# Gated cross-attention with RMS norm in split float32r products

A Trainium2 kernel in raw Bass, and a series of changes to it. Each change is traced through the code, then its result is given.

The kernel handles 32 batches of 112 rows in four groups of eight, each group also cut into seven tiles of 128 rows for the gate, context and norm. Every operand of a matrix product is split into a rounded high part and a low remainder, and each product sums high-by-high, high-by-low and low-by-high matmuls in one PSUM bank. The scalar engine writes high parts, exponentials, tanh and squares; the vector and GpSimd engines write low parts, the vector engine does the row arithmetic and GpSimd the inverse root of the norm; the sync engine loads and stores. Per batch the tensor engine runs scores, a transpose of the probabilities, the attend product and a transpose of its result, with query, gate and context work between them. Counting semaphores order the engines against each other, and a two-slot or four-slot buffer or a shared bank is reused only behind a count that covers its last reader.

## The inputs

The reference program's inputs, by name, type and shape:

~~~text
x: float32 [32, 112, 512]
ctx_1024: float32 [32, 375, 256]
L0_xattn_W_mem: float32 [512, 256]
L0_xattn_W_gate: float32 [512, 1024]
L0_xattn_b_gate: float32 [512]
L0_xattn_norm_w: float32 [512]
~~~

## The kernel

This version passes the check below.

~~~python
from contextlib import ExitStack
import concourse.bass as bass
from concourse import mybir
F32 = mybir.dt.float32
F32R = mybir.dt.float32r
ACT = mybir.ActivationFunctionType
ALU = mybir.AluOpType
AX = mybir.AxisListType
P = 128
BATCHES, ROWS, D = 32, 112, 512
KEYS, E = 375, 256
EPS = 1e-6
GROUP = 8
GROUPS = BATCHES // GROUP
COLS = GROUP * ROWS
TILES = COLS // P
DC, EC = D // P, E // P
KC = -(-KEYS // P)
KPAD = KC * P
KEVEN = KEYS + KEYS % 2
MEMT, MEM = EC * KEVEN, KC * E
UNITS = [(0, 256), (256, 320), (576, 320)]
PIECES = len(UNITS) * EC
WARM_UP = 8
SPLIT_AT = (4, 6, 7)
ALL = slice(0, D)
HALVES = [slice(0, D // 2), slice(D // 2, D)]
X_SLOTS = 4
def unit_of(batch):
    end = (batch + 1) * ROWS
    return next(u for u, (c, n) in enumerate(UNITS) if end <= c + n)
def last_tile_of(unit):
    c, n = UNITS[unit]
    return (c + n - 1) // P
LAST_SLOT = (TILES - 1) % 2
def x_slot_use(g, t):
    slot = t % X_SLOTS
    a_group = len(range(slot, TILES, X_SLOTS))
    return a_group * g + t // X_SLOTS + 1
def y_slot_use(g, t):
    a_group = len(range(t % 2, TILES, 2))
    return a_group * g + t // 2
def build_gated_cross_attention(nc, x_d, xT_d, mems_d, first_d, wmT_d, wgT_d, b_d, nw_d, out_d):
    ctx = ExitStack()
    with ctx:
        def sb(name, shape, dt=F32):
            return ctx.enter_context(nc.sbuf_tensor(name, shape, dt))
        def pb(name, shape):
            return ctx.enter_context(nc.psum_tensor(name, shape, F32))
        def sem(name):
            return ctx.enter_context(nc.semaphore(name))
        ident = sb("ident", [P, P])
        first_raw = sb("first_raw", [P, DC // 2 * (E + UNITS[0][1])])
        wm_hi, wm_lo = (sb(f"wm_{s}", [P, DC, E], F32R) for s in ("hi", "lo"))
        wmT_hi, wmT_lo = (sb(f"wmT_{s}", [P, EC, D], F32R) for s in ("hi", "lo"))
        wgx_hi, wgx_lo = (sb(f"wgx_{s}", [P, DC, D], F32R) for s in ("hi", "lo"))
        wga_hi, wga_lo = (sb(f"wga_{s}", [P, EC, D], F32R) for s in ("hi", "lo"))
        wgc_hi, wgc_lo = (sb(f"wgc_{s}", [P, DC, D], F32R) for s in ("hi", "lo"))
        zeros = sb("zeros", [P, D], mybir.dt.bfloat16)
        b_gate = sb("b_gate", [P, D])
        norm_w = sb("norm_w", [P, D])
        xT_raw = sb("xT_raw", [P, DC * COLS])
        xT_hi, xT_lo = (sb(f"xT_{s}", [P, DC, COLS], F32R) for s in ("hi", "lo"))
        qT_hi, qT_lo = (sb(f"qT_{s}", [P, EC, COLS], F32R) for s in ("hi", "lo"))
        amT_hi, amT_lo = (sb(f"amT_{s}", [P, EC, COLS], F32R) for s in ("hi", "lo"))
        mems_raw = sb("mems_raw", [P, 2, MEMT + MEM])
        memT_hi, memT_lo = (sb(f"memT_{s}", [P, 2, EC, KEVEN], F32R) for s in ("hi", "lo"))
        mem_hi, mem_lo = (sb(f"mem_{s}", [P, 2, KC, E], F32R) for s in ("hi", "lo"))
        probs = sb("probs", [ROWS, 2, KPAD])
        pT_hi, pT_lo = (sb(f"pT_{s}", [P, 2, KC, ROWS], F32R) for s in ("hi", "lo"))
        am = sb("am", [ROWS, E])
        x_rows = sb("x_rows", [P, X_SLOTS, D])
        work = sb("work", [P, 8, D])
        z, h, y = work[:, 0:2], work[:, 2:4], work[:, 4:6]
        u, squares = work[:, 6], work[:, 7]
        top = sb("top", [ROWS, 2])
        shift = sb("shift", [ROWS, 2])
        total = sb("total", [ROWS, 2])
        share = sb("share", [ROWS, 2])
        meansq = sb("meansq", [P, 4])
        guarded = sb("guarded", [P, 4])
        rstd = sb("rstd", [P, 2])
        minus_half = sb("minus_half", [P, 1])
        eps = sb("eps", [P, 1])
        def raw_of(unit, first=0, end=DC):
            c, n = UNITS[unit]
            flat = xT_raw[:, DC * c + first * n:DC * c + end * n]
            return flat.rearrange("p (i n) -> p i n", n=n)
        memT_raw = mems_raw[:, :, 0:MEMT].rearrange("p s (c n) -> p s c n", c=EC)
        mem_raw = mems_raw[:, :, MEMT:MEMT + MEM].rearrange("p s (c n) -> p s c n", c=KC)
        firsts = [first_raw[:], work[:, 4:6].rearrange("p s d -> p (s d)")]
        wm_halves = [a[:, 0:DC // 2 * E].rearrange("p (i e) -> p i e", e=E) for a in firsts]
        x0_halves = [a[:, DC // 2 * E:].rearrange("p (i n) -> p i n", i=DC // 2) for a in firsts]
        wmT_raw = first_raw[:].rearrange("p (c d) -> p c d", c=EC)
        wgc_raw = work[:, 0:DC]
        wgx_raw = x_rows
        q_ps = [pb(f"q_ps{i}", [P, D]) for i in range(2)]
        score_ps = pb("score_ps", [P, D])
        pT_ps = pb("pT_ps", [P, D])
        am_bank = pb("am_bank", [P, D])
        ctx_ps = pb("ctx_ps", [P, D])
        gate_ps = [pb(f"gate_ps{i}", [P, D]) for i in range(2)]
        wga_ps = [gate_ps[1], ctx_ps]
        first_ps = [pT_ps, am_bank]
        late_ps = [ctx_ps, gate_ps[LAST_SLOT - 1]]
        scores = score_ps[0:ROWS, 0:KEVEN]
        probsT = pT_ps[:, 0:KC * ROWS].rearrange("p (c n) -> p c n", c=KC)
        am_ps = am_bank[0:ROWS, 0:E]
        amT_ps = am_bank[:, E:E + EC * ROWS].rearrange("p (c n) -> p c n", c=EC)
        wmT_loaded, vectors_loaded = sem("wmT_loaded"), sem("vectors_loaded")
        first_loaded, wgx_loaded, wgc_loaded = sem("first_loaded"), sem("wgx_loaded"), sem("wgc_loaded")
        x0_hi_ready, x0_lo_ready = sem("x0_hi_ready"), sem("x0_lo_ready")
        x1_hi_ready, x1_lo_ready = sem("x1_hi_ready"), sem("x1_lo_ready")
        wgc_hi_ready, wgc_lo_ready = sem("wgc_hi_ready"), sem("wgc_lo_ready")
        zeros_ready = sem("zeros_ready")
        wm_hi_ready, wm_lo_ready = sem("wm_hi_ready"), sem("wm_lo_ready")
        wgx_hi_ready, wgx_lo_ready = sem("wgx_hi_ready"), sem("wgx_lo_ready")
        wmT_hi_ready, wmT_lo_ready = sem("wmT_hi_ready"), sem("wmT_lo_ready")
        wga_done, wga_hi_ready, wga_lo_ready = sem("wga_done"), sem("wga_hi_ready"), sem("wga_lo_ready")
        blank_ready, ident_ready, padding_ready = sem("blank_ready"), sem("ident_ready"), sem("padding_ready")
        constants_ready = sem("constants_ready")
        xT_loaded = [sem(f"xT_loaded{i}") for i in range(len(UNITS))]
        mems_loaded = [sem(f"mems_loaded{i}") for i in range(2)]
        x_loaded = [sem(f"x_loaded{i}") for i in range(X_SLOTS)]
        y_stored = [sem(f"y_stored{i}") for i in range(2)]
        xT_hi_ready, xT_lo_ready = sem("xT_hi_ready"), sem("xT_lo_ready")
        memT_hi_ready, memT_lo_ready = sem("memT_hi_ready"), sem("memT_lo_ready")
        mem_hi_ready, mem_lo_ready = sem("mem_hi_ready"), sem("mem_lo_ready")
        q_done, q_hi_ready, q_lo_ready = sem("q_done"), sem("q_hi_ready"), sem("q_lo_ready")
        scores_done, top_ready, shift_ready = sem("scores_done"), sem("top_ready"), sem("shift_ready")
        probs_ready, share_ready = sem("probs_ready"), sem("share_ready")
        pT_done, pT_hi_ready, pT_lo_ready = sem("pT_done"), sem("pT_hi_ready"), sem("pT_lo_ready")
        am_done, am_ready = sem("am_done"), sem("am_ready")
        amT_done, amT_hi_ready, amT_lo_ready = sem("amT_done"), sem("amT_hi_ready"), sem("amT_lo_ready")
        gate_x_done, gate_done, ctx_done = sem("gate_x_done"), sem("gate_done"), sem("ctx_done")
        z_ready, tanh_ready, u_ready, h_ready = sem("z_ready"), sem("tanh_ready"), sem("u_ready"), sem("h_ready")
        meansq_ready, guarded_ready, rstd_ready = sem("meansq_ready"), sem("guarded_ready"), sem("rstd_ready")
        y_ready = sem("y_ready")
        block = ctx.enter_context(nc.Block())
        @block.sync
        def _(sp):
            def load_xT(g, unit):
                c, n = UNITS[unit]
                sp.dma_start(xT_raw[:, DC * c:DC * (c + n)],
                             xT_d[g, :, DC * c:DC * (c + n)]).then_inc(xT_loaded[unit], 16)
            def load_memory(batch, slot):
                sp.dma_start(mems_raw[:, slot], mems_d[batch]).then_inc(mems_loaded[slot], 16)
            def load_memory_after(n, slot):
                sp.wait_ge(memT_lo_ready, n + 1)
                sp.wait_ge(mem_lo_ready, n + 1)
                load_memory(n + 2, slot)
            def load_x(tile, slot):
                sp.dma_start(x_rows[:, slot], x_d[tile]).then_inc(x_loaded[slot], 16)
            sp.dma_start(firsts[0], first_d[:, 0]).then_inc(first_loaded, 16)
            sp.dma_start(firsts[1], first_d[:, 1]).then_inc(xT_loaded[0], 16)
            load_xT(0, 1)
            sp.dma_start(wgc_raw, wgT_d[:, DC:2 * DC]).then_inc(wgc_loaded, 16)
            load_memory(0, 0)
            sp.dma_start(wgx_raw[:], wgT_d[:, 0:DC]).then_inc(wgx_loaded, 16)
            load_xT(0, 2)
            load_memory(1, 1)
            sp.wait_ge(wm_hi_ready, 2)
            sp.wait_ge(wm_lo_ready, 2)
            sp.wait_ge(x0_hi_ready, 1)
            sp.wait_ge(x0_lo_ready, 1)
            sp.wait_ge(xT_hi_ready, 1)
            sp.wait_ge(xT_lo_ready, 1)
            sp.dma_start(wmT_raw, wmT_d).then_inc(wmT_loaded, 16)
            load_memory_after(0, 0)
            sp.dma_start(b_gate[:], b_d.partition_broadcast(P)).then_inc(vectors_loaded, 16)
            sp.dma_start(norm_w[:], nw_d.partition_broadcast(P)).then_inc(vectors_loaded, 16)
            for slot in range(2):
                sp.sem_inc(y_stored[slot], 16)
            sp.wait_ge(wgx_lo_ready, DC)
            for t in range(X_SLOTS):
                load_x(t, t)
            def finish(g, t, last):
                sp.wait_ge(h_ready, TILES * g + t + 1)
                if t + X_SLOTS < TILES:
                    load_x(TILES * g + t + X_SLOTS, t % X_SLOTS)
                elif not last:
                    load_x(TILES * (g + 1) + t % X_SLOTS, t % X_SLOTS)
                sp.wait_ge(y_ready, TILES * g + t + 1)
                sp.dma_start(out_d[TILES * g + t], y[:, t % 2]).then_inc(y_stored[t % 2], 16)
            def group(g, last):
                for b in range(GROUP):
                    if not last or b + 3 < GROUP:
                        load_memory_after(GROUP * g + b + 1, (b + 1) % 2)
                    if not last and b in (1, 3, 5):
                        unit = b // 2
                        sp.wait_ge(xT_lo_ready, len(UNITS) * g + unit + 1)
                        load_xT(g + 1, unit)
                    if b >= 3:
                        finish(g, b - 3, last)
                finish(g, TILES - 2, last)
                if not last:
                    finish(g, TILES - 1, last)
            group(0, False)
            with sp.Fori(1, GROUPS - 1) as g:
                group(g, False)
            group(GROUPS - 1, True)
            for i, cols in enumerate(HALVES):
                sp.wait_ge(y_ready, TILES * GROUPS + i)
                sp.dma_start(out_d[TILES * GROUPS - 1][:, cols], y[:, LAST_SLOT, cols]).then_inc(y_stored[LAST_SLOT], 16)
            for slot in range(2):
                sp.wait_ge(y_stored[slot], 16 * (1 + y_slot_use(GROUPS, slot) + (slot == LAST_SLOT)))
        @block.tensor
        def _(pe):
            def product(out, lefts, rights, first=True, last=True):
                n = 3 * len(lefts)
                i = 0
                for (l_hi, l_lo), (r_hi, r_lo) in zip(lefts, rights):
                    for left, right in ((l_hi, r_hi), (l_hi, r_lo), (l_lo, r_hi)):
                        mm = pe.matmul(out, left, right, start=first and i == 0, stop=last and i == n - 1)
                        i += 1
                return mm
            WHOLE, OPEN, CLOSE = (0, 4), (0, 2), (2, 4)
            def chunks_of(part, n):
                return range(part[0] * n // 4, part[1] * n // 4)
            def q_piece(g, unit, half, part=WHOLE):
                n = EC * unit + half
                if half == 0 and part[0] == 0:
                    pe.wait_ge(xT_hi_ready, len(UNITS) * g + unit + 1)
                    pe.wait_ge(xT_lo_ready, len(UNITS) * g + unit + 1)
                if n >= 2 and part[0] == 0:
                    pe.wait_ge(q_lo_ready, PIECES * g + n - 1)
                c, w = UNITS[unit]
                es = slice(half * P, (half + 1) * P)
                mm = product(q_ps[n % 2][:, 0:w],
                             [(wm_hi[:, i, es], wm_lo[:, i, es]) for i in chunks_of(part, DC)],
                             [(xT_hi[:, i, c:c + w], xT_lo[:, i, c:c + w]) for i in chunks_of(part, DC)], part[0] == 0, part[1] == 4)
                if part[1] == 4:
                    mm.then_inc(q_done, 1)
            def score(g, b):
                pe.wait_ge(q_lo_ready, PIECES * g + EC * (unit_of(b) + 1))
                pe.wait_ge(memT_hi_ready, GROUP * g + b + 1)
                pe.wait_ge(memT_lo_ready, GROUP * g + b + 1)
                cols = slice(b * ROWS, (b + 1) * ROWS)
                product(scores,
                        [(qT_hi[:, c, cols], qT_lo[:, c, cols]) for c in range(EC)],
                        [(memT_hi[:, b % 2, c], memT_lo[:, b % 2, c]) for c in range(EC)]).then_inc(scores_done, 1)
            def probs_turn(g, b):
                pe.wait_ge(probs_ready, GROUP * g + b + 1)
                for c in range(KC):
                    mm = pe.transpose(probsT[:, c], probs[:, b % 2, c * P:(c + 1) * P], ident[0:ROWS, 0:ROWS])
                mm.then_inc(pT_done, 1)
            def attend(g, b):
                pe.wait_ge(pT_lo_ready, GROUP * g + b + 1)
                pe.wait_ge(mem_hi_ready, GROUP * g + b + 1)
                pe.wait_ge(mem_lo_ready, GROUP * g + b + 1)
                if b > 0:
                    pe.wait_ge(amT_lo_ready, GROUP * g + b)
                product(am_ps,
                        [(pT_hi[:, b % 2, c], pT_lo[:, b % 2, c]) for c in range(KC)],
                        [(mem_hi[:, b % 2, c], mem_lo[:, b % 2, c]) for c in range(KC)]).then_inc(am_done, 1)
            def am_turn(g, b):
                pe.wait_ge(am_ready, GROUP * g + b + 1)
                for c in range(EC):
                    mm = pe.transpose(amT_ps[:, c], am[:, c * P:(c + 1) * P], ident[0:ROWS, 0:ROWS])
                mm.then_inc(amT_done, 1)
            def gate_x(g, t, part=WHOLE):
                pe.wait_ge(wgx_lo_ready, part[1] * DC // 4)
                if t == 1:
                    pe.wait_ge(wga_lo_ready, 1)
                if t >= 2 and part[0] == 0:
                    pe.wait_ge(z_ready, TILES * g + t - 1)
                cols = slice(t * P, (t + 1) * P)
                mm = product(gate_ps[t % 2][:],
                             [(xT_hi[:, i, cols], xT_lo[:, i, cols]) for i in chunks_of(part, DC)],
                             [(wgx_hi[:, i], wgx_lo[:, i]) for i in chunks_of(part, DC)], part[0] == 0, False)
                if part[1] == 4:
                    mm.then_inc(gate_x_done, 1)
            def am_columns(t, part=WHOLE):
                cols = slice(t * P, (t + 1) * P)
                return [(amT_hi[:, c, cols], amT_lo[:, c, cols]) for c in chunks_of(part, EC)]
            def gate_am(g, t):
                pe.wait_ge(wga_lo_ready, EC)
                pe.wait_ge(amT_lo_ready, GROUP * g + t + 2)
                product(gate_ps[t % 2][:], am_columns(t),
                        [(wga_hi[:, c], wga_lo[:, c]) for c in range(EC)], first=False).then_inc(gate_done, 1)
            def context(g, t, part=WHOLE, cols=ALL, bank=ctx_ps):
                pe.wait_ge(wmT_lo_ready, EC)
                if t > 0 and part[0] == 0:
                    pe.wait_ge(u_ready, TILES * g + t)
                mm = product(bank[:, cols], am_columns(t, part),
                             [(wmT_hi[:, c, cols], wmT_lo[:, c, cols]) for c in chunks_of(part, EC)],
                             part[0] == 0, part[1] == 4)
                if part[1] == 4:
                    mm.then_inc(ctx_done, 1)
            def fillers(g, b, last):
                if b == 0:
                    return ([(q_piece, 1, 1)], [(gate_x, 0, OPEN)], [(q_piece, 2, 0, OPEN)])
                if b == 1:
                    return ([(q_piece, 2, 0, CLOSE), (gate_x, 0, CLOSE)], [(gate_x, 1, OPEN)], [(q_piece, 2, 1, OPEN)])
                if b == GROUP - 1 and last:
                    return ([(gate_x, b - 1, (0, 3))], [(gate_am, b - 2)], [(context, b - 2, OPEN)])
                gates = [(q_piece, 2, 1, CLOSE), (gate_x, 1, CLOSE)] if b == 2 else [(gate_x, b - 1)]
                return (gates, [(gate_am, b - 2)], [(context, b - 2)])
            def group(g, last, first=False):
                for b in range(GROUP):
                    after_scores, after_probs, after_am = fillers(g, b, last)
                    if first and b == 0:
                        after_scores = []
                    if b > 0:
                        score(g, b)
                    for what, *which in after_scores:
                        what(g, *which)
                    probs_turn(g, b)
                    for what, *which in after_probs:
                        what(g, *which)
                    attend(g, b)
                    for what, *which in after_am:
                        what(g, *which)
                    am_turn(g, b)
                if last:
                    context(g, TILES - 2, CLOSE)
                    gate_x(g, TILES - 1, (3, 4))
                    gate_am(g, TILES - 1)
                    for cols, bank in zip(HALVES, late_ps):
                        context(g, TILES - 1, cols=cols, bank=bank)
                else:
                    q_piece(g + 1, 0, 0)
                    gate_am(g, TILES - 1)
                    context(g, TILES - 1)
                    q_piece(g + 1, 0, 1)
                    q_piece(g + 1, 1, 0)
                    score(g + 1, 0)
            def warm_up(products):
                for _ in range(products):
                    pe.matmul(score_ps[:], zeros[:, 0:P], zeros[:], start=True, stop=True)
            def q_kind(bank, unit, half, chunks, left, right):
                c, n = UNITS[unit]
                for i in chunks:
                    mm = pe.matmul(bank[:, 0:n], left[:, i, half * P:(half + 1) * P], right[:, i, c:c + n],
                                   start=left is wm_hi and right is xT_hi and i == 0,
                                   stop=right is xT_lo and i == DC - 1)
                if right is xT_lo and chunks[-1] == DC - 1:
                    mm.then_inc(q_done, 1)
            def first_q(chunks, left, right):
                for half in range(EC):
                    q_kind(first_ps[half], 0, half, chunks, left, right)
            def wga_chunk(i):
                pe.wait_ge(wgc_hi_ready, i + 1)
                pe.wait_ge(wgc_lo_ready, i + 1)
                for c in range(EC):
                    es = slice(c * P, (c + 1) * P)
                    mm = product(wga_ps[c][:], [(wm_hi[:, i, es], wm_lo[:, i, es])], [(wgc_hi[:, i], wgc_lo[:, i])],
                                 i == 0, i == DC - 1)
                    if i == DC - 1:
                        mm.then_inc(wga_done, 1)
            pe.wait_ge(zeros_ready, 1)
            warm_up(WARM_UP)
            opening, closing = chunks_of(OPEN, DC), chunks_of(CLOSE, DC)
            pe.wait_ge(wm_hi_ready, 1)
            pe.wait_ge(x0_hi_ready, 1)
            first_q(opening, wm_hi, xT_hi)
            pe.wait_ge(wm_lo_ready, 1)
            first_q(opening, wm_lo, xT_hi)
            pe.wait_ge(x0_lo_ready, 1)
            first_q(opening, wm_hi, xT_lo)
            pe.wait_ge(wm_hi_ready, 2)
            pe.wait_ge(xT_hi_ready, 1)
            first_q(closing, wm_hi, xT_hi)
            pe.wait_ge(wm_lo_ready, 2)
            first_q(closing, wm_lo, xT_hi)
            pe.wait_ge(xT_lo_ready, 1)
            first_q(closing, wm_hi, xT_lo)
            pe.wait_ge(x1_hi_ready, 1)
            q_kind(q_ps[0], 1, 0, opening, wm_hi, xT_hi)
            q_kind(q_ps[0], 1, 0, opening, wm_lo, xT_hi)
            pe.wait_ge(x1_lo_ready, 1)
            q_kind(q_ps[0], 1, 0, opening, wm_hi, xT_lo)
            pe.wait_ge(xT_hi_ready, 2)
            q_kind(q_ps[0], 1, 0, closing, wm_hi, xT_hi)
            q_kind(q_ps[0], 1, 0, closing, wm_lo, xT_hi)
            pe.wait_ge(xT_lo_ready, 2)
            q_kind(q_ps[0], 1, 0, closing, wm_hi, xT_lo)
            q_piece(0, 1, 1)
            wga_chunk(0)
            wga_chunk(1)
            score(0, 0)
            wga_chunk(2)
            wga_chunk(3)
            pe.wait_ge(ident_ready, 1)
            group(0, False, True)
            with pe.Fori(1, GROUPS - 1) as g:
                group(g, False)
            group(GROUPS - 1, True)
        @block.scalar
        def _(act):
            def high(out, in_):
                return act.activation(out, in_, ACT.Copy)
            def split_xT(g, unit):
                c, n = UNITS[unit]
                act.wait_ge(xT_loaded[unit], 16 * (g + 1))
                high(xT_hi[:, :, c:c + n], raw_of(unit)).then_inc(xT_hi_ready, 1)
            def split_memT(g, b):
                act.wait_ge(mems_loaded[b % 2], 16 * (GROUP // 2 * g + b // 2 + 1))
                high(memT_hi[:, b % 2], memT_raw[:, b % 2]).then_inc(memT_hi_ready, 1)
            def split_mem(g, b):
                act.wait_ge(mems_loaded[b % 2], 16 * (GROUP // 2 * g + b // 2 + 1))
                high(mem_hi[:, b % 2], mem_raw[:, b % 2]).then_inc(mem_hi_ready, 1)
            def q_high(g, unit, half, banks=q_ps):
                c, w = UNITS[unit]
                n = EC * unit + half
                act.wait_ge(q_done, PIECES * g + n + 1)
                high(qT_hi[:, half, c:c + w], banks[n % 2][:, 0:w]).then_inc(q_hi_ready, 1)
            def exponentials(g, b):
                act.wait_ge(shift_ready, GROUP * g + b + 1)
                act.activation(probs[:, b % 2, 0:KEYS], scores[:, 0:KEYS], ACT.Exp,
                               bias=shift[:, b % 2:b % 2 + 1], scale=D ** -0.5,
                               accum_out=total[:, b % 2:b % 2 + 1]).then_inc(probs_ready, 1)
            def square(g, t, cols=ALL, i=0):
                slot = t % 2 if cols == ALL else 2 + i
                act.wait_ge(h_ready, TILES * g + t + 1 + i)
                act.activation(squares[:, cols], h[:, t % 2, cols], ACT.Square, scale=D ** -0.5,
                               accum_out=meansq[:, slot:slot + 1]).then_inc(meansq_ready, 1)
            def tanh(g, t, cols=ALL, i=0):
                act.wait_ge(z_ready, TILES * g + t + 1 + i)
                act.activation(z[:, t % 2, cols], z[:, t % 2, cols], ACT.Tanh, scale=0.5).then_inc(tanh_ready, 1)
            half = DC // 2
            c, n = UNITS[0]
            act.wait_ge(first_loaded, 16)
            high(wm_hi[:, 0:half], wm_halves[0]).then_inc(wm_hi_ready, 1)
            high(xT_hi[:, 0:half, c:c + n], x0_halves[0]).then_inc(x0_hi_ready, 1)
            act.wait_ge(xT_loaded[0], 16)
            high(wm_hi[:, half:DC], wm_halves[1]).then_inc(wm_hi_ready, 1)
            high(xT_hi[:, half:DC, c:c + n], x0_halves[1]).then_inc(xT_hi_ready, 1)
            def wga_high(c):
                act.wait_ge(wga_done, c + 1)
                high(wga_hi[:, c], wga_ps[c][:]).then_inc(wga_hi_ready, 1)
            def wgx_high(i):
                act.wait_ge(wgx_loaded, 16)
                high(wgx_hi[:, i], wgx_raw[:, i]).then_inc(wgx_hi_ready, 1)
            def wgc_high(i):
                act.wait_ge(wgc_loaded, 16)
                high(wgc_hi[:, i], wgc_raw[:, i]).then_inc(wgc_hi_ready, 1)
            def wmT_high(c):
                act.wait_ge(wmT_loaded, 16)
                high(wmT_hi[:, c], wmT_raw[:, c]).then_inc(wmT_hi_ready, 1)
            c, n = UNITS[1]
            act.wait_ge(xT_loaded[1], 16)
            high(xT_hi[:, 0:half, c:c + n], raw_of(1, 0, half)).then_inc(x1_hi_ready, 1)
            high(xT_hi[:, half:DC, c:c + n], raw_of(1, half, DC)).then_inc(xT_hi_ready, 1)
            q_high(0, 0, 0, first_ps)
            q_high(0, 0, 1, first_ps)
            wgc_high(0)
            wgc_high(1)
            q_high(0, 1, 0)
            split_memT(0, 0)
            q_high(0, 1, 1)
            wgc_high(2)
            wgc_high(3)
            split_mem(0, 0)
            wgx_high(0)
            wgx_high(1)
            split_xT(0, 2)
            act.wait_ge(padding_ready, 1)
            exponentials(0, 0)
            split_memT(0, 1)
            def group(g, last, first=False):
                for b in range(GROUP):
                    ahead = not last or b + 1 < GROUP
                    after = (g, b + 1) if b + 1 < GROUP else (g + 1, 0)
                    if first and b == 1:
                        wga_high(0)
                    elif b > 0 and ahead:
                        split_memT(*after)
                    if b > 0:
                        exponentials(g, b)
                    if first and b == 1:
                        wga_high(1)
                    elif b > 0 and ahead:
                        split_mem(*after)
                    if b >= 3:
                        square(g, b - 3)
                    if b in (1, 2) and not (first and b == 1):
                        q_high(g, 2, b - 1)
                    act.wait_ge(pT_done, GROUP * g + b + 1)
                    high(pT_hi[:, b % 2], probsT).then_inc(pT_hi_ready, 1)
                    if first and b == 1:
                        split_memT(*after)
                        q_high(g, 2, 0)
                        wmT_high(0)
                    if b == 0:
                        if not first:
                            split_memT(*after)
                            q_high(g, 1, 1)
                        else:
                            wgx_high(2)
                            wgx_high(3)
                        split_mem(*after)
                    if not last and b in SPLIT_AT:
                        unit = SPLIT_AT.index(b)
                        act.wait_ge(gate_x_done, TILES * g + last_tile_of(unit) + 1)
                        split_xT(g + 1, unit)
                    act.wait_ge(share_ready, GROUP * g + b + 1)
                    act.wait_ge(am_done, GROUP * g + b + 1)
                    act.activation(am[:], am_ps, ACT.Copy,
                                   scale=share[:, b % 2:b % 2 + 1]).then_inc(am_ready, 1)
                    if b >= 2:
                        tanh(g, b - 2)
                    act.wait_ge(amT_done, GROUP * g + b + 1)
                    high(amT_hi[:, :, b * ROWS:(b + 1) * ROWS], amT_ps).then_inc(amT_hi_ready, 1)
                    if first and b == 1:
                        wmT_high(1)
                        split_mem(*after)
                square(g, TILES - 2)
                if last:
                    for i, cols in enumerate(HALVES):
                        tanh(g, TILES - 1, cols, i)
                    for i, cols in enumerate(HALVES):
                        square(g, TILES - 1, cols, i)
                else:
                    q_high(g + 1, 0, 0)
                    tanh(g, TILES - 1)
                    q_high(g + 1, 0, 1)
                    square(g, TILES - 1)
                    q_high(g + 1, 1, 0)
                    exponentials(g + 1, 0)
            group(0, False, first=True)
            with act.Fori(1, GROUPS - 1) as g:
                group(g, False)
            group(GROUPS - 1, True)
        @block.vector
        def _(dve):
            def low(out, in_, high):
                return dve.tensor_tensor(out, in_, high.bitcast(F32), ALU.subtract)
            def q_low(g, unit, half, banks=q_ps):
                c, w = UNITS[unit]
                n = EC * unit + half
                dve.wait_ge(q_hi_ready, PIECES * g + n + 1)
                low(qT_lo[:, half, c:c + w], banks[n % 2][:, 0:w],
                    qT_hi[:, half, c:c + w]).then_inc(q_lo_ready, 1)
            def maximum(g, b):
                s = slice(b % 2, b % 2 + 1)
                dve.wait_ge(scores_done, GROUP * g + b + 1)
                dve.tensor_reduce(top[:, s], scores[:, 0:KEYS], AX.X, ALU.max).then_inc(top_ready, 1)
                dve.wait_ge(top_ready, GROUP * g + b + 1)
                dve.tensor_scalar(shift[:, s], top[:, s], -D ** -0.5, None, ALU.mult).then_inc(shift_ready, 1)
            def shares(g, b):
                s = slice(b % 2, b % 2 + 1)
                dve.wait_ge(probs_ready, GROUP * g + b + 1)
                dve.reciprocal(share[:, s], total[:, s]).then_inc(share_ready, 1)
            def pT_low(g, b):
                dve.wait_ge(pT_hi_ready, GROUP * g + b + 1)
                low(pT_lo[:, b % 2], probsT, pT_hi[:, b % 2]).then_inc(pT_lo_ready, 1)
            def amT_low(g, b):
                cols = slice(b * ROWS, (b + 1) * ROWS)
                dve.wait_ge(amT_hi_ready, GROUP * g + b + 1)
                low(amT_lo[:, :, cols], amT_ps, amT_hi[:, :, cols]).then_inc(amT_lo_ready, 1)
            def add_bias(g, t, cols=ALL):
                dve.wait_ge(vectors_loaded, 32)
                dve.wait_ge(gate_done, TILES * g + t + 1)
                dve.tensor_tensor(z[:, t % 2, cols], gate_ps[t % 2][:, cols], b_gate[:, cols], ALU.add).then_inc(z_ready, 1)
            def gate_context(g, t, cols=ALL, i=0, bank=ctx_ps):
                dve.wait_ge(tanh_ready, TILES * g + t + 1 + i)
                dve.wait_ge(ctx_done, TILES * g + t + 1 + i)
                dve.scalar_tensor_tensor(out=u[:, cols], in0=z[:, t % 2, cols], scalar=1.0, in1=bank[:, cols],
                                         op0=ALU.add, op1=ALU.mult).then_inc(u_ready, 1)
            def fuse(g, t, cols=ALL, i=0):
                dve.wait_ge(x_loaded[t % X_SLOTS], 16 * x_slot_use(g, t))
                dve.wait_ge(u_ready, TILES * g + t + 1 + i)
                dve.scalar_tensor_tensor(out=h[:, t % 2, cols], in0=u[:, cols], scalar=0.5,
                                         in1=x_rows[:, t % X_SLOTS, cols],
                                         op0=ALU.mult, op1=ALU.add).then_inc(h_ready, 1)
            def norm(g, t, cols=ALL):
                dve.wait_ge(rstd_ready, TILES * g + t + 1)
                dve.wait_ge(y_stored[t % 2], 16 * (y_slot_use(g, t) + 1))
                dve.scalar_tensor_tensor(out=y[:, t % 2, cols], in0=h[:, t % 2, cols],
                                         scalar=rstd[:, t % 2:t % 2 + 1], in1=norm_w[:, cols], op0=ALU.mult, op1=ALU.mult).then_inc(y_ready, 1)
            dve.memset(zeros[:], 0.0).then_inc(zeros_ready, 1)
            dve.memset(probs[:, :, KEYS:KPAD], 0.0).then_inc(padding_ready, 1)
            dve.memset(minus_half[:], -0.5).then_inc(constants_ready, 1)
            dve.memset(eps[:], EPS).then_inc(constants_ready, 1)
            half = DC // 2
            c, n = UNITS[0]
            dve.wait_ge(wm_hi_ready, 1)
            low(wm_lo[:, 0:half], wm_halves[0], wm_hi[:, 0:half]).then_inc(wm_lo_ready, 1)
            dve.wait_ge(x0_hi_ready, 1)
            low(xT_lo[:, 0:half, c:c + n], x0_halves[0], xT_hi[:, 0:half, c:c + n]).then_inc(x0_lo_ready, 1)
            dve.wait_ge(wm_hi_ready, 2)
            low(wm_lo[:, half:DC], wm_halves[1], wm_hi[:, half:DC]).then_inc(wm_lo_ready, 1)
            dve.wait_ge(xT_hi_ready, 1)
            low(xT_lo[:, half:DC, c:c + n], x0_halves[1], xT_hi[:, half:DC, c:c + n]).then_inc(xT_lo_ready, 1)
            def wgc_low(i):
                dve.wait_ge(wgc_hi_ready, i + 1)
                low(wgc_lo[:, i], wgc_raw[:, i], wgc_hi[:, i]).then_inc(wgc_lo_ready, 1)
            def wmT_low(c):
                dve.wait_ge(wmT_hi_ready, c + 1)
                low(wmT_lo[:, c], wmT_raw[:, c], wmT_hi[:, c]).then_inc(wmT_lo_ready, 1)
            def wga_low(c):
                dve.wait_ge(wga_hi_ready, c + 1)
                low(wga_lo[:, c], wga_ps[c][:], wga_hi[:, c]).then_inc(wga_lo_ready, 1)
            def wgx_low(i):
                dve.wait_ge(wgx_hi_ready, i + 1)
                low(wgx_lo[:, i], wgx_raw[:, i], wgx_hi[:, i]).then_inc(wgx_lo_ready, 1)
            def memT_low(b):
                dve.wait_ge(memT_hi_ready, b + 1)
                low(memT_lo[:, b], memT_raw[:, b], memT_hi[:, b]).then_inc(memT_lo_ready, 1)
            def mem_low(b):
                dve.wait_ge(mem_hi_ready, b + 1)
                low(mem_lo[:, b], mem_raw[:, b], mem_hi[:, b]).then_inc(mem_lo_ready, 1)
            c, n = UNITS[1]
            dve.wait_ge(x1_hi_ready, 1)
            low(xT_lo[:, 0:half, c:c + n], raw_of(1, 0, half), xT_hi[:, 0:half, c:c + n]).then_inc(x1_lo_ready, 1)
            dve.wait_ge(xT_hi_ready, 2)
            low(xT_lo[:, half:DC, c:c + n], raw_of(1, half, DC), xT_hi[:, half:DC, c:c + n]).then_inc(xT_lo_ready, 1)
            q_low(0, 0, 0, first_ps)
            q_low(0, 0, 1, first_ps)
            wgc_low(0)
            wgc_low(1)
            q_low(0, 1, 0)
            memT_low(0)
            q_low(0, 1, 1)
            wgc_low(2)
            wgc_low(3)
            mem_low(0)
            maximum(0, 0)
            wgx_low(0)
            wgx_low(1)
            c, n = UNITS[2]
            dve.wait_ge(xT_hi_ready, 3)
            low(xT_lo[:, :, c:c + n], raw_of(2), xT_hi[:, :, c:c + n]).then_inc(xT_lo_ready, 1)
            def group(g, last, first=False):
                for b in range(GROUP):
                    if b >= 3:
                        gate_context(g, b - 3)
                    if b >= 1:
                        amT_low(g, b - 1)
                    if b > 0:
                        maximum(g, b)
                    if first and b == 1:
                        wga_low(0)
                        mem_low(1)
                        wga_low(1)
                    if first and b == 2:
                        wmT_low(1)
                    if b >= 3:
                        fuse(g, b - 3)
                    shares(g, b)
                    pT_low(g, b)
                    if b == 0 and not first:
                        q_low(g, 1, 1)
                    if first and b == 0:
                        memT_low(1)
                        wgx_low(2)
                        wgx_low(3)
                    if b in (1, 2):
                        q_low(g, 2, b - 1)
                    if first and b == 1:
                        wmT_low(0)
                    if b >= 2:
                        add_bias(g, b - 2)
                    if b >= 3:
                        norm(g, b - 3)
                amT_low(g, GROUP - 1)
                gate_context(g, TILES - 2)
                fuse(g, TILES - 2)
                if last:
                    for cols in HALVES:
                        add_bias(g, TILES - 1, cols)
                    for i, cols in enumerate(HALVES):
                        gate_context(g, TILES - 1, cols, i, late_ps[i])
                    for i, cols in enumerate(HALVES):
                        fuse(g, TILES - 1, cols, i)
                    norm(g, TILES - 2)
                    for cols in HALVES:
                        norm(g, TILES - 1, cols)
                else:
                    q_low(g + 1, 0, 0)
                    add_bias(g, TILES - 1)
                    norm(g, TILES - 2)
                    gate_context(g, TILES - 1)
                    q_low(g + 1, 0, 1)
                    fuse(g, TILES - 1)
                    maximum(g + 1, 0)
                    q_low(g + 1, 1, 0)
                    norm(g, TILES - 1)
            group(0, False, first=True)
            with dve.Fori(1, GROUPS - 1) as g:
                group(g, False)
            group(GROUPS - 1, True)
        @block.gpsimd
        def _(pool):
            def low(out, in_, high):
                return pool.tensor_tensor(out, in_, high.bitcast(F32), ALU.subtract)
            def split_xT(g, unit):
                c, n = UNITS[unit]
                pool.wait_ge(xT_hi_ready, len(UNITS) * g + unit + 1)
                low(xT_lo[:, :, c:c + n], raw_of(unit), xT_hi[:, :, c:c + n]).then_inc(xT_lo_ready, 1)
            def split_memT(g, b):
                pool.wait_ge(memT_hi_ready, GROUP * g + b + 1)
                low(memT_lo[:, b % 2], memT_raw[:, b % 2], memT_hi[:, b % 2]).then_inc(memT_lo_ready, 1)
            def split_mem(g, b):
                pool.wait_ge(mem_hi_ready, GROUP * g + b + 1)
                low(mem_lo[:, b % 2], mem_raw[:, b % 2], mem_hi[:, b % 2]).then_inc(mem_lo_ready, 1)
            def inverse_rms(g, t):
                s = slice(t % 2, t % 2 + 1)
                pool.wait_ge(meansq_ready, TILES * g + t + 1)
                pool.tensor_tensor(guarded[:, s], meansq[:, s], eps[:], ALU.add).then_inc(guarded_ready, 1)
                pool.wait_ge(guarded_ready, TILES * g + t + 1)
                pool.tensor_tensor(rstd[:, s], guarded[:, s], minus_half[:], ALU.pow).then_inc(rstd_ready, 1)
            pool.memset(ident[:], 0.0).then_inc(blank_ready, 1)
            pool.wait_ge(blank_ready, 1)
            pool.affine_select(out=ident[:], in_=ident[:], compare_op=ALU.not_equal, fill=1.0, base=0,
                               pattern=[[-1, P]], channel_multiplier=1).then_inc(ident_ready, 1)
            pool.wait_ge(constants_ready, 2)
            def group(g, last, first=False):
                for b in range(GROUP):
                    ahead = (not last or b + 1 < GROUP) and not (first and b == 0)
                    if first and b == 1:
                        pool.wait_ge(memT_lo_ready, 2)
                        pool.wait_ge(mem_lo_ready, 2)
                    after = (g, b + 1) if b + 1 < GROUP else (g + 1, 0)
                    if ahead:
                        split_memT(*after)
                    if b >= 3:
                        inverse_rms(g, b - 3)
                    if ahead:
                        split_mem(*after)
                    if not last and b in SPLIT_AT:
                        split_xT(g + 1, SPLIT_AT.index(b))
                inverse_rms(g, TILES - 2)
                if not last:
                    inverse_rms(g, TILES - 1)
            group(0, False, first=True)
            with pool.Fori(1, GROUPS - 1) as g:
                group(g, False)
            group(GROUPS - 1, True)
            a, b = slice(2, 3), slice(3, 4)
            n = TILES * GROUPS
            pool.wait_ge(meansq_ready, n)
            pool.tensor_tensor(guarded[:, a], meansq[:, a], eps[:], ALU.add).then_inc(guarded_ready, 1)
            pool.wait_ge(guarded_ready, n)
            pool.wait_ge(meansq_ready, n + 1)
            pool.tensor_tensor(guarded[:, b], guarded[:, a], meansq[:, b], ALU.add).then_inc(guarded_ready, 1)
            pool.wait_ge(guarded_ready, n + 1)
            pool.tensor_tensor(rstd[:, LAST_SLOT:LAST_SLOT + 1], guarded[:, b], minus_half[:], ALU.pow).then_inc(rstd_ready, 1)
def kernel(x, ctx_1024, L0_xattn_W_mem, L0_xattn_W_gate, L0_xattn_b_gate, L0_xattn_norm_w):
    import numpy as np
    import concourse.bacc as bacc
    from concourse.bass_utils import run_bass_kernel_spmd
    x, memory, w_mem, w_gate, b_gate, norm_w = (
        np.asarray(a) for a in (x, ctx_1024, L0_xattn_W_mem, L0_xattn_W_gate, L0_xattn_b_gate, L0_xattn_norm_w))
    def chunked(a):
        *lead, rows, n = a.shape
        return np.ascontiguousarray(np.swapaxes(a.reshape(*lead, rows // P, P, n), -3, -2))
    def by_unit(a):
        blocks = [a[..., c:c + n].reshape(GROUPS, P, DC * n) for c, n in UNITS]
        return np.ascontiguousarray(np.concatenate(blocks, axis=-1))
    def padded(a, axis, size):
        width = [(0, 0)] * a.ndim
        width[axis] = (0, size - a.shape[axis])
        return np.pad(a, width)
    arrays = {
        "x": np.ascontiguousarray(x.reshape(GROUPS * TILES, P, D)),
        "xT": by_unit(chunked(np.swapaxes(x.reshape(GROUPS, COLS, D), 1, 2))),
        "mems": np.concatenate([chunked(padded(np.swapaxes(memory, 1, 2), 2, KEVEN)).reshape(BATCHES, P, MEMT),
                                chunked(padded(memory, 1, KPAD)).reshape(BATCHES, P, MEM)], axis=2),
        "first": np.concatenate([chunked(w_mem).reshape(P, 2, DC // 2 * E),
                                 by_unit(chunked(np.swapaxes(x.reshape(GROUPS, COLS, D), 1, 2)))[0, :, 0:DC * UNITS[0][1]].reshape(P, 2, -1)],
                                axis=2),
        "wmT": chunked(w_mem.T),
        "wgT": chunked(w_gate.T),
        "b": np.ascontiguousarray(b_gate),
        "nw": np.ascontiguousarray(norm_w),
    }
    nc = bacc.Bacc("TRN2", target_bir_lowering=False, num_devices=1)
    args = [nc.dram_tensor(f"in_{n}", a.shape, F32, kind="ExternalInput").ap() for n, a in arrays.items()]
    out = nc.dram_tensor("out", (GROUPS * TILES, P, D), F32, kind="ExternalOutput").ap()
    build_gated_cross_attention(nc, *args, out)
    r = run_bass_kernel_spmd(nc, [{f"in_{n}": a for n, a in arrays.items()}], core_ids=[0])
    return r.results[0]["out"].reshape(BATCHES, ROWS, D)
~~~

## The check

Each version is built for the chip and then run in the instruction-level simulator with its race detector on. The run must end, and the outputs must be finite and agree with the reference within bounds. A version can fail by a data race (a PSUM bank conflict among them), a semaphore race, a deadlock, NaN or inf, wrong values, a read of memory that it has not written, or a refusal by the build. The simulator fills memory that was never written with NaN and refuses most reads of bytes that still belong to an earlier tile.

## Change 1, to the kernel above

~~~diff
--- before.py
+++ after.py
@@ -206,14 +206,18 @@
                 sp.wait_ge(y_stored[slot], 16 * (1 + y_slot_use(GROUPS, slot) + (slot == LAST_SLOT)))
         @block.tensor
         def _(pe):
+            def high_lefts(out, lefts, rights, first=True):
+                for i, ((l_hi, _), (r_hi, _)) in enumerate(zip(lefts, rights)):
+                    pe.matmul(out, l_hi, r_hi, start=first and i == 0, stop=False)
+                for (l_hi, _), (_, r_lo) in zip(lefts, rights):
+                    pe.matmul(out, l_hi, r_lo, start=False, stop=False)
+            def low_lefts(out, lefts, rights, last=True):
+                for i, ((_, l_lo), (r_hi, _)) in enumerate(zip(lefts, rights)):
+                    mm = pe.matmul(out, l_lo, r_hi, start=False, stop=last and i == len(lefts) - 1)
+                return mm
             def product(out, lefts, rights, first=True, last=True):
-                n = 3 * len(lefts)
-                i = 0
-                for (l_hi, l_lo), (r_hi, r_lo) in zip(lefts, rights):
-                    for left, right in ((l_hi, r_hi), (l_hi, r_lo), (l_lo, r_hi)):
-                        mm = pe.matmul(out, left, right, start=first and i == 0, stop=last and i == n - 1)
-                        i += 1
-                return mm
+                high_lefts(out, lefts, rights, first)
+                return low_lefts(out, lefts, rights, last)
             WHOLE, OPEN, CLOSE = (0, 4), (0, 2), (2, 4)
             def chunks_of(part, n):
                 return range(part[0] * n // 4, part[1] * n // 4)
@@ -232,20 +236,24 @@
                 if part[1] == 4:
                     mm.then_inc(q_done, 1)
             def score(g, b):
-                pe.wait_ge(q_lo_ready, PIECES * g + EC * (unit_of(b) + 1))
+                cols = slice(b * ROWS, (b + 1) * ROWS)
+                q = [(qT_hi[:, c, cols], qT_lo[:, c, cols]) for c in range(EC)]
+                memory = [(memT_hi[:, b % 2, c], memT_lo[:, b % 2, c]) for c in range(EC)]
+                pe.wait_ge(q_hi_ready, PIECES * g + EC * (unit_of(b) + 1))
                 pe.wait_ge(memT_hi_ready, GROUP * g + b + 1)
                 pe.wait_ge(memT_lo_ready, GROUP * g + b + 1)
-                cols = slice(b * ROWS, (b + 1) * ROWS)
-                product(scores,
-                        [(qT_hi[:, c, cols], qT_lo[:, c, cols]) for c in range(EC)],
-                        [(memT_hi[:, b % 2, c], memT_lo[:, b % 2, c]) for c in range(EC)]).then_inc(scores_done, 1)
+                high_lefts(scores, q, memory)
+                pe.wait_ge(q_lo_ready, PIECES * g + EC * (unit_of(b) + 1))
+                low_lefts(scores, q, memory).then_inc(scores_done, 1)
             def probs_turn(g, b):
                 pe.wait_ge(probs_ready, GROUP * g + b + 1)
                 for c in range(KC):
                     mm = pe.transpose(probsT[:, c], probs[:, b % 2, c * P:(c + 1) * P], ident[0:ROWS, 0:ROWS])
                 mm.then_inc(pT_done, 1)
             def attend(g, b):
-                pe.wait_ge(pT_lo_ready, GROUP * g + b + 1)
+                turned = [(pT_hi[:, b % 2, c], pT_lo[:, b % 2, c]) for c in range(KC)]
+                memory = [(mem_hi[:, b % 2, c], mem_lo[:, b % 2, c]) for c in range(KC)]
+                pe.wait_ge(pT_hi_ready, GROUP * g + b + 1)
                 pe.wait_ge(mem_hi_ready, GROUP * g + b + 1)
                 pe.wait_ge(mem_lo_ready, GROUP * g + b + 1)
                 if b > 0:
@@ -274,10 +282,12 @@
                 cols = slice(t * P, (t + 1) * P)
                 return [(amT_hi[:, c, cols], amT_lo[:, c, cols]) for c in chunks_of(part, EC)]
             def gate_am(g, t):
+                weights = [(wga_hi[:, c], wga_lo[:, c]) for c in range(EC)]
                 pe.wait_ge(wga_lo_ready, EC)
+                pe.wait_ge(amT_hi_ready, GROUP * g + t + 2)
+                high_lefts(gate_ps[t % 2][:], am_columns(t), weights, first=False)
                 pe.wait_ge(amT_lo_ready, GROUP * g + t + 2)
-                product(gate_ps[t % 2][:], am_columns(t),
-                        [(wga_hi[:, c], wga_lo[:, c]) for c in range(EC)], first=False).then_inc(gate_done, 1)
+                low_lefts(gate_ps[t % 2][:], am_columns(t), weights).then_inc(gate_done, 1)
             def context(g, t, part=WHOLE, cols=ALL, bank=ctx_ps):
                 pe.wait_ge(wmT_lo_ready, EC)
                 if t > 0 and part[0] == 0:
~~~

The change makes `product` issue its matmuls grouped by left operand through `high_lefts` and `low_lefts`, splits the waits of `score` and `gate_am` around them, and has `attend` wait on `pT_hi_ready` in place of `pT_lo_ready`. Two things are to be checked: whether every matmul that reads `pT_lo` follows a wait that covers `pT_low`'s write, and whether each accumulation group sets `start` only on its first matmul.

`pT_low` on the vector engine waits for `pT_hi_ready`, writes `pT_lo[:, b % 2]` and increments `pT_lo_ready`. `attend` waits for `pT_hi_ready`, `mem_hi_ready`, `mem_lo_ready` and, for `b > 0`, `amT_lo_ready`; no line of the tensor queue now waits for `pT_lo_ready`. Its `product` call issues six `high_lefts` matmuls, then three `low_lefts` matmuls whose left operand is `pT_lo`. The lists `turned` and `memory` are built and never used.

Take group 0, batch 0. One increment of `pT_hi_ready` releases both `pT_low(0, 0)` and `attend(0, 0)`. The furthest vector work the tensor queue has waited for is `wgx_low(1)`, through `wgx_lo_ready` at 2 in the opening part of `gate_x`. After it the vector queue still has the unit 2 split, `shares` and `pT_low`. Nothing orders the read of `pT_lo` after its write.

`start` is `first and i == 0` in the first loop of `high_lefts` and False in its second loop and in `low_lefts`, so each group is opened once. The flags hold, but the unordered read of `pT_lo` is a data race.

Verdict: it fails with a data race.

Result: the version failed with a data race.

~~~text
RaceCondition: Single-core race (core 0)
READ(pT_lo) without proper synchronization with prior op WRITE(pT_lo) which is DVE instruction #27, but this READ is only synchronized with DVE instructions through #24.
Prior Instruction I-2769 : DVE TensorTensor wait:S[pT_hi_ready]>=1 out=[dt.float32r@pT_lo_set:[[672, 128], [1, 336]]] in=[dt.float32@pT_ps_set:[[512, 128], [1, 336]], dt.float32@pT_hi_set:[[672, 128], [1, 336]]] op=AluOpType.subtract  update:S[pT_lo_ready]++1
Current Instruction I-521 :  PE Matmult out=[dt.float32@am_bank_set:[[512, 112], [1, 256]]] in=[dt.float32r@mem_hi_set:[[1536, 128], [1, 256]], dt.float32r@pT_lo_set:[[672, 128], [1, 112]]] start_tensor_calc=False stop_tensor_calc=False tile_size=(128, 128) tile_position=(0, 0) 
~~~

## Change 2, to the kernel above

~~~diff
--- before.py
+++ after.py
@@ -206,14 +206,18 @@
                 sp.wait_ge(y_stored[slot], 16 * (1 + y_slot_use(GROUPS, slot) + (slot == LAST_SLOT)))
         @block.tensor
         def _(pe):
+            def high_lefts(out, lefts, rights, first=True):
+                for i, ((l_hi, _), (r_hi, _)) in enumerate(zip(lefts, rights)):
+                    pe.matmul(out, l_hi, r_hi, start=first and i == 0, stop=False)
+                for (l_hi, _), (_, r_lo) in zip(lefts, rights):
+                    pe.matmul(out, l_hi, r_lo, start=False, stop=False)
+            def low_lefts(out, lefts, rights, last=True):
+                for i, ((_, l_lo), (r_hi, _)) in enumerate(zip(lefts, rights)):
+                    mm = pe.matmul(out, l_lo, r_hi, start=False, stop=last and i == len(lefts) - 1)
+                return mm
             def product(out, lefts, rights, first=True, last=True):
-                n = 3 * len(lefts)
-                i = 0
-                for (l_hi, l_lo), (r_hi, r_lo) in zip(lefts, rights):
-                    for left, right in ((l_hi, r_hi), (l_hi, r_lo), (l_lo, r_hi)):
-                        mm = pe.matmul(out, left, right, start=first and i == 0, stop=last and i == n - 1)
-                        i += 1
-                return mm
+                high_lefts(out, lefts, rights, first)
+                return low_lefts(out, lefts, rights, last)
             WHOLE, OPEN, CLOSE = (0, 4), (0, 2), (2, 4)
             def chunks_of(part, n):
                 return range(part[0] * n // 4, part[1] * n // 4)
@@ -232,27 +236,31 @@
                 if part[1] == 4:
                     mm.then_inc(q_done, 1)
             def score(g, b):
-                pe.wait_ge(q_lo_ready, PIECES * g + EC * (unit_of(b) + 1))
+                cols = slice(b * ROWS, (b + 1) * ROWS)
+                q = [(qT_hi[:, c, cols], qT_lo[:, c, cols]) for c in range(EC)]
+                memory = [(memT_hi[:, b % 2, c], memT_lo[:, b % 2, c]) for c in range(EC)]
+                pe.wait_ge(q_hi_ready, PIECES * g + EC * (unit_of(b) + 1))
                 pe.wait_ge(memT_hi_ready, GROUP * g + b + 1)
                 pe.wait_ge(memT_lo_ready, GROUP * g + b + 1)
-                cols = slice(b * ROWS, (b + 1) * ROWS)
-                product(scores,
-                        [(qT_hi[:, c, cols], qT_lo[:, c, cols]) for c in range(EC)],
-                        [(memT_hi[:, b % 2, c], memT_lo[:, b % 2, c]) for c in range(EC)]).then_inc(scores_done, 1)
+                high_lefts(scores, q, memory)
+                pe.wait_ge(q_lo_ready, PIECES * g + EC * (unit_of(b) + 1))
+                low_lefts(scores, q, memory).then_inc(scores_done, 1)
             def probs_turn(g, b):
                 pe.wait_ge(probs_ready, GROUP * g + b + 1)
                 for c in range(KC):
                     mm = pe.transpose(probsT[:, c], probs[:, b % 2, c * P:(c + 1) * P], ident[0:ROWS, 0:ROWS])
                 mm.then_inc(pT_done, 1)
             def attend(g, b):
-                pe.wait_ge(pT_lo_ready, GROUP * g + b + 1)
+                turned = [(pT_hi[:, b % 2, c], pT_lo[:, b % 2, c]) for c in range(KC)]
+                memory = [(mem_hi[:, b % 2, c], mem_lo[:, b % 2, c]) for c in range(KC)]
+                pe.wait_ge(pT_hi_ready, GROUP * g + b + 1)
                 pe.wait_ge(mem_hi_ready, GROUP * g + b + 1)
                 pe.wait_ge(mem_lo_ready, GROUP * g + b + 1)
                 if b > 0:
                     pe.wait_ge(amT_lo_ready, GROUP * g + b)
-                product(am_ps,
-                        [(pT_hi[:, b % 2, c], pT_lo[:, b % 2, c]) for c in range(KC)],
-                        [(mem_hi[:, b % 2, c], mem_lo[:, b % 2, c]) for c in range(KC)]).then_inc(am_done, 1)
+                high_lefts(am_ps, turned, memory)
+                pe.wait_ge(pT_lo_ready, GROUP * g + b + 1)
+                low_lefts(am_ps, turned, memory).then_inc(am_done, 1)
             def am_turn(g, b):
                 pe.wait_ge(am_ready, GROUP * g + b + 1)
                 for c in range(EC):
@@ -274,10 +282,12 @@
                 cols = slice(t * P, (t + 1) * P)
                 return [(amT_hi[:, c, cols], amT_lo[:, c, cols]) for c in chunks_of(part, EC)]
             def gate_am(g, t):
+                weights = [(wga_hi[:, c], wga_lo[:, c]) for c in range(EC)]
                 pe.wait_ge(wga_lo_ready, EC)
+                pe.wait_ge(amT_hi_ready, GROUP * g + t + 2)
+                high_lefts(gate_ps[t % 2][:], am_columns(t), weights, first=False)
                 pe.wait_ge(amT_lo_ready, GROUP * g + t + 2)
-                product(gate_ps[t % 2][:], am_columns(t),
-                        [(wga_hi[:, c], wga_lo[:, c]) for c in range(EC)], first=False).then_inc(gate_done, 1)
+                low_lefts(gate_ps[t % 2][:], am_columns(t), weights).then_inc(gate_done, 1)
             def context(g, t, part=WHOLE, cols=ALL, bank=ctx_ps):
                 pe.wait_ge(wmT_lo_ready, EC)
                 if t > 0 and part[0] == 0:
~~~

The change splits `product` into `high_lefts` and `low_lefts`, and `score`, `attend` and `gate_am` now wait for the high left operand before the first and the low one before the second. Two things are to be checked: whether `start` falls only on the first matmul of each accumulation group, and whether `probs_turn` rewrites `pT_ps` only after `pT_low` has read it.

`high_lefts` passes `start=first and i == 0` in its first loop; its second loop and `low_lefts` pass `start=False`. `score` and `attend` leave `first` True, so one matmul of six and one of nine carry the flag, each the first issued. `gate_am` passes `first=False`, so its six add to what `gate_x` left in `gate_ps[t % 2]`. Only a wait stands between the two halves. The Trainium skill's page "PSUM — Partial Sum Buffer" says the flag clears the written bits of the bank in the quadrants written; here that happens before any partial sum exists.

`pT_low(g, b)` reads `probsT` and raises `pT_lo_ready` to `GROUP * g + b + 1`. `attend(g, b)` waits for exactly that count before `low_lefts`, and the next `probs_turn` stands behind it in the tensor queue, across groups too. Before batch 0, `pT_ps` held the first query piece; `score(0, 0)` waits for `q_lo_ready` at 2, which follows `q_low(0, 0, 0, first_ps)`. So `pT_ps` is rewritten only after its readers, and each low operand is read behind its own count.

Verdict: it passes the check.

Result: the version passed the check.

## Change 3, on top of change 2

~~~diff
--- before.py
+++ after.py
@@ -236,15 +236,13 @@
                 if part[1] == 4:
                     mm.then_inc(q_done, 1)
             def score(g, b):
-                cols = slice(b * ROWS, (b + 1) * ROWS)
-                q = [(qT_hi[:, c, cols], qT_lo[:, c, cols]) for c in range(EC)]
-                memory = [(memT_hi[:, b % 2, c], memT_lo[:, b % 2, c]) for c in range(EC)]
-                pe.wait_ge(q_hi_ready, PIECES * g + EC * (unit_of(b) + 1))
+                pe.wait_ge(q_lo_ready, PIECES * g + EC * (unit_of(b) + 1))
                 pe.wait_ge(memT_hi_ready, GROUP * g + b + 1)
                 pe.wait_ge(memT_lo_ready, GROUP * g + b + 1)
-                high_lefts(scores, q, memory)
-                pe.wait_ge(q_lo_ready, PIECES * g + EC * (unit_of(b) + 1))
-                low_lefts(scores, q, memory).then_inc(scores_done, 1)
+                cols = slice(b * ROWS, (b + 1) * ROWS)
+                product(scores,
+                        [(qT_hi[:, c, cols], qT_lo[:, c, cols]) for c in range(EC)],
+                        [(memT_hi[:, b % 2, c], memT_lo[:, b % 2, c]) for c in range(EC)]).then_inc(scores_done, 1)
             def probs_turn(g, b):
                 pe.wait_ge(probs_ready, GROUP * g + b + 1)
                 for c in range(KC):
~~~

The change returns `score` to one `product` call behind `q_lo_ready`, `memT_hi_ready` and `memT_lo_ready`, while `attend` and `gate_am` keep their split waits. Two things are to be checked: whether `attend` writes `am_bank` only after `amT_low` has read the previous batch's `amT_ps`, and whether every `context` call reads `amT_lo` behind a wait that covers its columns.

`am_bank` holds `am_ps` in columns 0 to 255 and `amT_ps` behind it. `amT_low(g, b - 1)` reads `amT_ps` and raises `amT_lo_ready` to `GROUP * g + b`; `attend(g, b)` waits for that count, for `b > 0`, ahead of `high_lefts`. Batch 0 of a later group follows `gate_am(g, TILES - 1)` of the group before, whose wait is for all eight of that group's increments. In group 0 the bank held a query piece, and `score(0, 0)` waits for `q_lo_ready` at 2, which follows `q_low(0, 0, 1, first_ps)`. The bank is therefore free at each `attend`.

`context` has no wait on `amT_lo_ready` of its own. Tile `t` ends at column `128t + 127`, which lies in batch `t + 1`, for tile 6 column 895 in batch 7. `gate_am(g, t)` waits for `GROUP * g + t + 2`, and every `context` of tile `t` stands after it: `fillers` puts it after `attend` of the same batch, the last group's `CLOSE` part comes later still, and tile 6 follows its `gate_am`. Every read is covered.

Verdict: it passes the check.

Result: the version passed the check.

## Change 4, on top of change 3

~~~diff
--- before.py
+++ after.py
@@ -249,16 +249,14 @@
                     mm = pe.transpose(probsT[:, c], probs[:, b % 2, c * P:(c + 1) * P], ident[0:ROWS, 0:ROWS])
                 mm.then_inc(pT_done, 1)
             def attend(g, b):
-                turned = [(pT_hi[:, b % 2, c], pT_lo[:, b % 2, c]) for c in range(KC)]
-                memory = [(mem_hi[:, b % 2, c], mem_lo[:, b % 2, c]) for c in range(KC)]
-                pe.wait_ge(pT_hi_ready, GROUP * g + b + 1)
+                pe.wait_ge(pT_lo_ready, GROUP * g + b + 1)
                 pe.wait_ge(mem_hi_ready, GROUP * g + b + 1)
                 pe.wait_ge(mem_lo_ready, GROUP * g + b + 1)
                 if b > 0:
                     pe.wait_ge(amT_lo_ready, GROUP * g + b)
-                high_lefts(am_ps, turned, memory)
-                pe.wait_ge(pT_lo_ready, GROUP * g + b + 1)
-                low_lefts(am_ps, turned, memory).then_inc(am_done, 1)
+                product(am_ps,
+                        [(pT_hi[:, b % 2, c], pT_lo[:, b % 2, c]) for c in range(KC)],
+                        [(mem_hi[:, b % 2, c], mem_lo[:, b % 2, c]) for c in range(KC)]).then_inc(am_done, 1)
             def am_turn(g, b):
                 pe.wait_ge(am_ready, GROUP * g + b + 1)
                 for c in range(EC):
@@ -280,12 +278,10 @@
                 cols = slice(t * P, (t + 1) * P)
                 return [(amT_hi[:, c, cols], amT_lo[:, c, cols]) for c in chunks_of(part, EC)]
             def gate_am(g, t):
-                weights = [(wga_hi[:, c], wga_lo[:, c]) for c in range(EC)]
                 pe.wait_ge(wga_lo_ready, EC)
-                pe.wait_ge(amT_hi_ready, GROUP * g + t + 2)
-                high_lefts(gate_ps[t % 2][:], am_columns(t), weights, first=False)
                 pe.wait_ge(amT_lo_ready, GROUP * g + t + 2)
-                low_lefts(gate_ps[t % 2][:], am_columns(t), weights).then_inc(gate_done, 1)
+                product(gate_ps[t % 2][:], am_columns(t),
+                        [(wga_hi[:, c], wga_lo[:, c]) for c in range(EC)], first=False).then_inc(gate_done, 1)
             def context(g, t, part=WHOLE, cols=ALL, bank=ctx_ps):
                 pe.wait_ge(wmT_lo_ready, EC)
                 if t > 0 and part[0] == 0:
~~~

The change returns `attend` and `gate_am` to single `product` calls behind `pT_lo_ready` and `amT_lo_ready`, so only the matmul order inside `product` differs from the printed kernel. Two things are to be checked: whether the three kinds of partial product are each issued once per chunk, and whether `start` stays right where a group spans several calls, as in `gate_x` and `wga_chunk`.

For `n` chunks, `high_lefts` issues `n` matmuls of `l_hi` by `r_hi` and `n` of `l_hi` by `r_lo`; `low_lefts` issues `n` of `l_lo` by `r_hi`. That is `3n`: six in `score`, nine in `attend`, twelve in a whole `gate_x`, the printed kernel's terms in another order. No part gives an empty list: `(3, 4)` of `DC` is one chunk, and `OPEN` of `EC` is one. `low_lefts` returns its last matmul, and the Trainium skill's page "TensorE: Matmul & The Clock Gate" says matmuls complete in program order, so the increment on it covers the whole group.

`gate_x` passes `part[0] == 0`, so `CLOSE` and `(3, 4)` have no `start`; `gate_am` passes `first=False` and closes the group. `wga_chunk` passes `i == 0`, so chunks 1 to 3 add. Its two sums lie in `gate_ps[1]` and `ctx_ps`, each `[P, D]` of fp32, 2 KiB, one bank apiece. `score(0, 0)` between chunks 1 and 2 opens `score_ps`, and the matmuls between `gate_x` parts write other banks too, so no open sum is cleared.

Verdict: it passes the check.

Result: the version passed the check.
